# Two-layer transformer with latent and flow attention and mixture-of-experts blocks

A Trainium2 kernel in raw Bass, and a series of changes to it. Each change is traced through the code, then its result is given.

Each compute engine runs its own `Fori` loop over the 8 batch items, and `Signal.at(b, k)` turns a count within one trip into an absolute semaphore value. Layer 0 runs 74 attention steps, of which 72 start a head or a tile, and then 32 expert units, beside which the last attention stages finish; layer 1 runs 32 expert units with the flow attention spread between them. For an expert unit the tensor engine writes the gate to `ps` bank `u % 2` and the up projection to bank `2 + u % 2`. The scalar engine computes `Tanh` into `ffn_t`, the vector engine forms `ffn_g` and `ffn_gu` (Pool forms the odd `ffn_gu` of layer 1), and Pool applies the routing weight into one of four `ffn_h` slots. The tensor engine then accumulates the down projection in banks 4 and 5, and semaphore counts, with each engine's program order, keep the rotating slots in order.

## The inputs

The reference program's inputs, by name, type and shape:

~~~text
L0_attn_h_t: float32 [8, 1024, 128]
L0_attn_W_DQ: float32 [128, 32]
L0_attn_b_DQ: float32 [32]
L0_attn_W_UQ: float32 [32, 1024]
L0_attn_b_UQ: float32 [1024]
L0_attn_W_DKV: float32 [128, 32]
L0_attn_b_DKV: float32 [32]
L0_attn_W_UK: float32 [32, 1024]
L0_attn_b_UK: float32 [1024]
L0_attn_W_UV: float32 [32, 1024]
L0_attn_b_UV: float32 [1024]
L0_attn_W_QR: float32 [32, 256]
L0_attn_b_QR: float32 [256]
L0_attn_W_KR: float32 [128, 32]
L0_attn_b_KR: float32 [32]
L0_attn_W_O: float32 [1024, 128]
L0_attn_b_O: float32 [128]
L0_ffn_router_w: float32 [8, 128]
L0_ffn_w_gate: float32 [8, 256, 128]
L0_ffn_w_up: float32 [8, 256, 128]
L0_ffn_w_down: float32 [8, 128, 256]
L1_attn_qkv_w: float32 [384, 128]
L1_attn_qkv_b: float32 [384]
L1_attn_proj_w: float32 [128, 128]
L1_attn_proj_b: float32 [128]
L1_ffn_router_weight: float32 [8, 128]
L1_ffn_router_bias: float32 [8]
L1_ffn_gate_up_proj: float32 [8, 512, 128]
L1_ffn_gate_up_proj_bias: float32 [8, 512]
L1_ffn_down_proj: float32 [8, 128, 256]
L1_ffn_down_proj_bias: float32 [8, 128]
~~~

## The kernel

This version passes the check below. Parts that the changes do not touch are left out, as marked.

~~~python
from contextlib import ExitStack
import numpy as np
import concourse.bass as bass
from concourse import mybir
F32 = mybir.dt.float32
F32R = mybir.dt.float32r
ALU = mybir.AluOpType
ACT = mybir.ActivationFunctionType
X = mybir.AxisListType.X
P = 128
BATCH = 8
SEQ = 1024
NT = SEQ // P
D = 128
BANK = 512
HALVES = SEQ // BANK
LN_EPS = 1e-5
H0, DK, DC, DR = 8, 128, 32, 32
KD = DC + DR
SCALE = 1.0 / float(np.sqrt(DK + DR))
QUAD = P // DC
QUADS = H0 // QUAD
GROUPS = QUADS * NT
TILES = GROUPS * QUAD
STEPS = H0 + TILES
T_LAG = 2
INV_LAG = 1
VALUES_LAG = 3
SCALES_LAG = 7
SCALED_LAG = 8
OUTPUT_LAG = 9
ADDED_LAG = 10
ROUTER_STEP = 8
ROUTER_EXP_STEPS = (18, 20)
GATES_STEP = QUAD + NT * QUAD + 3
UNIT_STEP = STEPS + T_LAG
NORM_STATS = 8
NORM_VAR = 13
NORM_APPLY = 17
NEXT_TRANSPOSE = 25
NEXT_KEYS = 28
H1, D1 = 16, 8
EPS1 = 1e-6
E, F = 8, 256
FH = F // P
UNITS = E * FH * HALVES
JITTER2 = 0.02
TOP_K = 4
ALPHA, LIMIT = 1.702, 7.0
MINUS_INF = -3.0e38
FLOW_SIGMOID = 0
FLOW_SUMS = 2
FLOW_WEIGHTS = (3, 5, 7, 8)
FLOW_BIAS = 9
FLOW_SUMS2 = 10
FLOW_CONSERVED = (11, 13)
FLOW_ALLOC = 14
FLOW_VALUES = 15
FLOW_KV = 17
FLOW_OUT = 19
FLOW_PROJ = 22
DOWN_LAG = 3
DVE_STEPS = 54
DVE_STEPS_BEFORE = 3
POOL_STEPS = 2 * E + UNITS // 2
def step_of(t):
    return t + (t // (NT * QUAD) + 1) * QUAD
def use_of(w):
    quad, s = divmod(w, QUAD + NT * QUAD)
    if not 0 <= w < STEPS:
        return None, None
    return (quad * QUAD + s, None) if s < QUAD else (None, quad * NT * QUAD + s - QUAD)
def group_at(w, lag):
    t = use_of(w - lag)[1]
    return t // QUAD if t is not None and t % QUAD == QUAD - 1 else None
class Signal:
    def __init__(self, sem, per, start):
        self.sem, self.per, self.start = sem, per, start
    def at(self, b, k):
        return k if b is None else b.times(self.per) + (self.start + k)
class Sequence:
    def __init__(self, engine, index):
        self.engine, self.index, self.products = engine, index, {}
    def times(self, n):
        if n not in self.products:
            self.products[n] = self.engine.snap(self.index * n)
        return self.products[n]
def two_layer_kernel(nc, ins, out):
    with ExitStack() as ctx:
        def sb(name, shape, dt=F32):
            return ctx.enter_context(nc.sbuf_tensor(name, shape, dt))
        def signal(name, per=0, start=0):
            return Signal(ctx.enter_context(nc.semaphore(name)), per, start)
# ... lines 94 to 168 left out
        def prep(parts, *shape):
            n = int(np.prod(shape))
            v = room[0:parts, take[0]:take[0] + n]
            take[0] += n
            return v.rearrange("p (a b) -> p a b", a=shape[0]) if len(shape) > 1 else v
# ... lines 174 to 183 left out
        ps = ctx.enter_context(nc.psum_tensor("ps", [P, 8, BANK], F32))
        def banks(a, n=2):
            return ps[:, a:a + n, :].rearrange("p a b -> p (a b)")
# ... lines 187 to 269 left out
        ALL_WEIGHTS = 16 * (len(loads) + len(rows))
# ... lines 271 to 294 left out
        def _(pool):
# ... lines 296 to 313 left out
            def inverse_deviation(b, k):
                pool.wait_ge(var_ready.sem, var_ready.at(b, k))
                nc.gpsimd.tensor_tensor(rstd[:, :], var_eps[:, :], minus_half[:, :], ALU.pow
                                        ).then_inc(rstd_ready.sem, 1)
            inverse_deviation(None, 1)
            with pool.Fori(0, BATCH) as index:
                b = Sequence(pool, index)
                steps = 0
                for l in range(2):
                    if l == 1:
                        inverse_deviation(b, 2)
                    for u in range(UNITS):
                        e, c = u // (FH * HALVES), u % HALVES
                        if u == 0 or (u % (FH * HALVES) == 2 and e + 1 < E):
                            to = 0 if u == 0 else e + 1
                            if u == 0:
                                pool.wait_ge(rows_ready.sem, rows_ready.at(b, 32 * (l + 1)))
                            else:
                                pool.wait_ge(h_ready.sem, h_ready.at(b, l * UNITS + u))
                            pool.sem_inc(pool_carrier.sem, 1)
                            nc.gpsimd.partition_broadcast(
# ... lines 335 to 337 left out
                            pool.wait_ge(pool_step.sem, pool_step.at(b, steps))
                        if l == 1 and u % 2 == 1:
                            if u >= 3:
                                pool.wait_ge(h_ready.sem, h_ready.at(b, UNITS + u - 1))
                            pool.wait_ge(g_free.sem, g_free.at(b, UNITS + u + 1))
                            nc.gpsimd.tensor_tensor(ffn_gu[:, 1, :], ffn_g[:, u % 3, :], ffn_u[:, u % 3, :], ALU.mult
                                                    ).then_inc(pool_step.sem, 1)
                            steps += 1
                            pool.wait_ge(pool_step.sem, pool_step.at(b, steps))
                        else:
                            pool.wait_ge(gu_done.sem, gu_done.at(b, u + 1 if l == 0 else UNITS + u // 2 + 1))
                        if u >= 4:
                            pool.wait_ge(down_done.sem, down_done.at(b, l * UNITS + u - 3))
                        nc.gpsimd.tensor_tensor(ffn_h[u % 4], ffn_gu[:, u % 2, :],
                                                gate_bc[:, e % 2, c * BANK:(c + 1) * BANK], ALU.mult
                                                ).then_inc(h_ready.sem, 1)
                        if l == 0 and u == NORM_VAR + 1:
                            inverse_deviation(b, 1)
                assert steps == POOL_STEPS, steps
        @block.scalar
        def _(act):
            act.wait_ge(weights_in.sem, ALL_WEIGHTS)
            for l in range(2):
                nc.scalar.mul(w_down[l][:, :, :], w_down[l][:, :, :], 0.5).then_inc(prep_act.sem, 1)
            def copy_xT(b, l, before, bank):
                for c in range(2):
                    act.wait_ge(normT_ready.sem, normT_ready.at(b, before + c + 1))
                    nc.scalar.copy(xT[l][:, c * BANK:(c + 1) * BANK], ps[:, bank + c, :]).then_inc(xT_ready.sem, 1)
            def router_exp(b, k):
                act.wait_ge(shift_ready.sem, shift_ready.at(b, k + 1))
                src = r_c if k == 1 else r_a
                nc.scalar.activation(r_exp[:, k % 2, :, :], src[:, :, :], ACT.Exp).then_inc(r_exp_done.sem, 1)
            def copy_gatesT(b, l):
                act.wait_ge(gateT_mm.sem, gateT_mm.at(b, l + 1))
                nc.scalar.copy(gate_wT[:, :], banks(4)[0:E, :]).then_inc(gateT_ready.sem, 1)
            def experts_out(b, l):
                for c in range(HALVES):
                    act.wait_ge(down_done.sem, down_done.at(b, (l + 1) * UNITS))
                    nc.scalar.copy(y_T[:, c * BANK:(c + 1) * BANK], ps[:, 4 + c, :]).then_inc(yT_ready.sem, 1)
            copy_xT(None, 0, 0, 6)
            with act.Fori(0, BATCH) as index:
                b = Sequence(act, index)
                def query_high(h):
                    act.wait_ge(q_proj.sem, q_proj.at(b, h + 1))
                    nc.scalar.activation(q_parts[:, h % QUAD, 0, :], banks(2 * (h % 2)), ACT.Identity,
                                         bias=b_q[:, h:h + 1]).then_inc(q_high.sem, 1)
                def attention_step(w):
                    t = use_of(w - T_LAG)[1]
                    if t is not None:
                        act.wait_ge(pT_low.sem, pT_low.at(b, t + 1))
                        if t >= 2 * QUAD:
                            act.wait_ge(u_ready.sem, u_ready.at(b, t // QUAD - 1))
                        nc.scalar.copy(probsT[:, t % (2 * QUAD), 0:BANK], ps[:, 4, :]).then_inc(low_copied.sem, 1)
                    h, t = use_of(w)
                    if h is not None:
                        query_high(h)
                    if t is not None:
                        act.wait_ge(max_ready.sem, max_ready.at(b, t + 1))
                        if t >= 3:
                            act.wait_ge(pT_high.sem, pT_high.at(b, t - 2))
                        g = t // QUAD
                        if g >= 2 and t % QUAD == 0:
                            act.wait_ge(inv_ready.sem, inv_ready.at(b, g - 1))
                        nc.scalar.activation(probs[:, t % 3, :], banks(2 * (t % 2)), ACT.Exp,
                                             bias=neg_max[:, t % 4:t % 4 + 1],
                                             accum_out=row_sum[:, g % 2, t % QUAD:t % QUAD + 1]
                                             ).then_inc(exp_done.sem, 1)
                    if w in ROUTER_EXP_STEPS:
                        router_exp(b, ROUTER_EXP_STEPS.index(w))
                    if w == GATES_STEP + 1:
                        copy_gatesT(b, 0)
                    g = group_at(w, SCALES_LAG)
                    if g is not None:
                        act.wait_ge(u_ready.sem, u_ready.at(b, g + 1))
                        if g >= 2:
                            act.wait_ge(u_scaled.sem, u_scaled.at(b, g - 1))
                        nc.scalar.copy(scale_sb[:, g % 2, :], ps[:, 6 + g % 2, P:2 * P]).then_inc(scale_ready.sem, 1)
                for w in range(UNIT_STEP):
                    attention_step(w)
                for u in range(UNITS):
                    act.wait_ge(gu_ready.sem, gu_ready.at(b, u + 1))
                    if u >= 2:
                        act.wait_ge(g_free.sem, g_free.at(b, u - 1))
                    nc.scalar.activation(ffn_t[:, u % 2, :], ps[:, u % 2, :], ACT.Tanh, scale=0.5
                                         ).then_inc(tanh_done.sem, 1)
                    attention_step(UNIT_STEP + u)
                experts_out(b, 0)
                copy_xT(b, 1, 0, 4)
                router_exp(b, 2)
                copy_gatesT(b, 1)
                act.wait_ge(z_ready.sem, z_ready.at(b, NT))
                nc.scalar.activation(qkv[:, :, 0:2 * D], qkv[:, :, 0:2 * D], ACT.Tanh, scale=0.5
                                     ).then_inc(sig_tanh.sem, 1)
                for u in range(UNITS):
                    if u >= 3 and u % 2 == 1:
                        act.wait_ge(gu_done.sem, gu_done.at(b, UNITS + (u - 3) // 2 + 1))
                    elif u >= 3:
                        act.wait_ge(h_ready.sem, h_ready.at(b, UNITS + u - 2))
                    act.wait_ge(gu_ready.sem, gu_ready.at(b, UNITS + u + 1))
                    f = u // HALVES
                    nc.scalar.activation(ffn_u[:, u % 3, :], ps[:, 2 + u % 2, :], ACT.Identity,
                                         bias=b_up[:, f:f + 1]).then_inc(up_copied.sem, 1)
                    act.wait_ge(gate_lim.sem, gate_lim.at(b, u + 1))
                    if u >= 2:
                        act.wait_ge(g_free.sem, g_free.at(b, UNITS + u - 1))
                    nc.scalar.activation(ffn_t[:, u % 2, :], ffn_g[:, u % 3, :], ACT.Tanh, scale=0.5 * ALPHA
                                         ).then_inc(tanh_done.sem, 1)
                    if u in (FLOW_SUMS2, FLOW_SUMS2 + 1):
                        c = u - FLOW_SUMS2
                        act.wait_ge(qnT_mm.sem, qnT_mm.at(b, c + 1))
                        nc.scalar.copy(q_normT[:, c * BANK:(c + 1) * BANK], ps[:, 6, :]).then_inc(qnT_ready.sem, 1)
                    if u == FLOW_ALLOC:
                        act.wait_ge(conserved_ready.sem, conserved_ready.at(b, 1))
                        nc.scalar.activation(sink_alloc[:, :], conserved[:, 0, :], ACT.Tanh, scale=0.5
                                             ).then_inc(flow_act.sem, 1)
                        nc.scalar.activation(source_exp[:, :], conserved[:, 1, :], ACT.Exp).then_inc(flow_act.sem, 1)
                    if u == FLOW_OUT + 2:
                        for c in range(2):
                            act.wait_ge(headsT_mm.sem, headsT_mm.at(b, c + 1))
                            nc.scalar.copy(heads_outT[:, c * BANK:(c + 1) * BANK], ps[:, 6 + c, :]
                                           ).then_inc(headsT_ready.sem, 1)
                    if u == NEXT_TRANSPOSE + 1:
                        copy_xT(b, 0, 2, 6)
                experts_out(b, 1)
        @block.vector
        def _(dve):
            dve.wait_ge(weights_in.sem, ALL_WEIGHTS)
            dve.wait_ge(prep_mm.sem, 1)
            for h in range(H0):
                for half in range(2):
                    nc.vector.tensor_scalar(absorbed[:, h, half * KD:half * KD + DC],
                                            ps[0:DC + 1, 0, h * DC:(h + 1) * DC], SCALE, None, ALU.mult)
                    last = nc.vector.tensor_scalar(absorbed[:, h, half * KD + DC:(half + 1) * KD], q_rope[:, h, :],
                                                   SCALE, None, ALU.mult)
                last.then_inc(prep_sb.sem, 1)
            dve.wait_ge(prep_mm.sem, 2)
# ... lines 474 to 481 left out
            def link(ins, aggregates_next=False):
                count[0] += 1
                ins.then_inc(dve_step.sem, 1)
                dve.wait_ge(dve_step.sem, dve_step.at(b, count[0]))
                if aggregates_next:
                    nc.vector.memset(spare[:, 0:1], 0.0)
            def norm_stats(x, tiles):
                for n in tiles:
                    last = nc.vector.bn_stats(stats[:, n, :], x[:, n, :])
                return last
            def norm_variance():
                for n in range(NT):
                    last = nc.vector.bn_aggr(mean_var[:, n, :], stats[:, n, :])
                link(last)
                nc.vector.tensor_scalar(var_eps[:, :], mean_var[:, :, 1], LN_EPS, None, ALU.add
                                        ).then_inc(var_ready.sem, 1)
            def norm_apply(l, x, tiles):
                for n in tiles:
                    nc.vector.tensor_scalar(x_norm[l][:, n, :], x[:, n, :], mean_var[:, n, 0:1], rstd[:, n:n + 1],
                                            ALU.subtract, ALU.mult).then_inc(norm_ready.sem, 1)
            def make_keys():
                dve.wait_ge(k_proj.sem, k_proj.at(b, 1))
# ... lines 504 to 516 left out
            with dve.Fori(0, BATCH) as index:
                b, count[0] = Sequence(dve, index), 0
                def wide(v):
                    return v.unsqueeze(2).to_broadcast([P, NT, E])
                def ranks():
# ... lines 522 to 526 left out
                    link(nc.vector.tensor_tensor(pair_b, pair_b,
                                                 earlier[:, :, :].unsqueeze(1).to_broadcast([P, NT, E, E]), ALU.mult))
                    yield
                    link(nc.vector.tensor_tensor(pair_a, pair_a, pair_b, ALU.add))
# ... lines 531 to 533 left out
                def route_two():
# ... lines 535 to 543 left out
                    yield from ranks()
                    link(nc.vector.tensor_scalar(r_b[:, :, :], rank[:, :, :], 0.0, MINUS_INF, ALU.is_equal, ALU.mult))
                    yield
                    link(nc.vector.tensor_tensor(r_b[:, :, :], r_b[:, :, :], logits[:, :, :], ALU.add))
# ... lines 548 to 556 left out
                    for k, (top, total) in enumerate(((top1, r_s1), (top2, r_s2))):
# ... lines 558 to 561 left out
                        link(nc.vector.scalar_tensor_tensor(r_e[:, :, :], r_e[:, :, :], JITTER2, gate_w[:, :, :],
                                                            ALU.mult, ALU.add))
                        yield
                        dve.wait_ge(r_exp_done.sem, r_exp_done.at(b, k + 1))
                        link(nc.vector.scalar_tensor_tensor(r_e[:, :, :], r_e[:, :, :], 0.0, r_exp[:, k, :, :],
                                                            ALU.is_ge, ALU.mult))
                        yield
                        link(nc.vector.tensor_reduce(total[:, :], r_e[:, :, :], X, ALU.add))
# ... lines 570 to 572 left out
                    link(nc.vector.scalar_tensor_tensor(r_e[:, :, :], rank[:, :, :], 0.0, wide(r_s1[:, :]),
                                                        ALU.is_equal, ALU.mult))
                    yield
                    link(nc.vector.scalar_tensor_tensor(r_d[:, :, :], rank[:, :, :], 1.0, wide(r_s2[:, :]),
                                                        ALU.is_equal, ALU.mult))
                    yield
                    nc.vector.tensor_tensor(gate_w[:, :, :], r_e[:, :, :], r_d[:, :, :], ALU.add
                                            ).then_inc(gate_ready.sem, 1)
                    yield
                def route_four():
# ... lines 583 to 593 left out
                    link(nc.vector.scalar_tensor_tensor(r_e[:, :, :], rank[:, :, :], TOP_K - 0.5, r_exp[:, 0, :, :],
                                                        ALU.is_lt, ALU.mult))
                    yield
                    link(nc.vector.tensor_reduce(r_s1[:, :], r_e[:, :, :], X, ALU.add))
                    link(nc.vector.reciprocal(r_s1[:, :], r_s1[:, :]))
                    nc.vector.tensor_tensor(gate_w[:, :, :], r_e[:, :, :], wide(r_s1[:, :]), ALU.mult
                                            ).then_inc(gate_ready.sem, 1)
                    yield
# ... lines 602 to 608 left out
                def attention_step(w):
                    h, t = use_of(w)
                    if h is not None:
                        dve.wait_ge(q_high.sem, q_high.at(b, h + 1))
                        nc.vector.scalar_tensor_tensor(
                            q_parts[:, h % QUAD, 1, :], banks(2 * (h % 2)), b_q[:, h:h + 1],
                            q_parts[:, h % QUAD, 0, :].bitcast(F32), ALU.add, ALU.subtract).then_inc(q_ready.sem, 1)
                    if t is not None:
                        dve.wait_ge(scores_ready.sem, scores_ready.at(b, t + 1))
                        if t >= 4:
                            dve.wait_ge(exp_done.sem, exp_done.at(b, t - 3))
                        nc.vector.tensor_reduce(neg_max[:, t % 4:t % 4 + 1], banks(2 * (t % 2)), X, ALU.max,
                                                negate=True).then_inc(max_ready.sem, 1)
                    if ROUTER_STEP <= w < GATES_STEP:
                        next(route, None)
                    t = use_of(w - T_LAG)[1]
                    if t is not None:
                        dve.wait_ge(pT_high.sem, pT_high.at(b, t + 1))
                        if t >= 2 * QUAD:
                            dve.wait_ge(u_ready.sem, u_ready.at(b, t // QUAD - 1))
                        nc.vector.tensor_copy(probsT[:, t % (2 * QUAD), BANK:SEQ], ps[:, 5, :]
                                              ).then_inc(high_copied.sem, 1)
                    g = group_at(w, INV_LAG)
                    if g is not None:
                        dve.wait_ge(exp_done.sem, exp_done.at(b, (g + 1) * QUAD))
                        if g >= 2:
                            dve.wait_ge(u_ready.sem, u_ready.at(b, g - 1))
                        nc.vector.reciprocal(inv_sum[:, g % 2, :], row_sum[:, g % 2, :]).then_inc(inv_ready.sem, 1)
                    g = group_at(w, SCALED_LAG)
                    if g is not None:
                        dve.wait_ge(scale_ready.sem, scale_ready.at(b, g + 1))
                        if g >= 2:
                            dve.wait_ge(o_ready.sem, o_ready.at(b, g - 1))
                        nc.vector.tensor_tensor(o_latent[:, g % 2, :], ps[:, 6 + g % 2, 0:P],
                                                scale_sb[:, g % 2, :], ALU.mult).then_inc(u_scaled.sem, 1)
                    g = group_at(w, ADDED_LAG)
                    if g is not None:
                        n = g % NT
                        dve.wait_ge(o_ready.sem, o_ready.at(b, g + 1))
                        if g >= NT:
                            dve.wait_ge(o_added.sem, o_added.at(b, g - NT + 1))
                        nc.vector.tensor_tensor(x_mid[:, n, :], x_mid[:, n, :],
                                                ps[:, 6 + g % 2, 2 * P:3 * P], ALU.add
                                                ).then_inc(o_added.sem, 1)
                for w in range(UNIT_STEP):
                    attention_step(w)
                    if w == 0:
                        dve.wait_ge(latent_mm.sem, latent_mm.at(b, 1))
                        next(route)
                        nc.vector.tensor_tensor(latent[:, :, :],
                                                ps[:, 5, 0:NT * DC].rearrange("p (n c) -> p n c", c=DC),
                                                b_dkv[:, :].unsqueeze(1).to_broadcast([P, NT, DC]), ALU.add
                                                ).then_inc(latent_ready.sem, 1)
                    if w == 2:
                        dve.wait_ge(y_stored.sem, y_stored.at(b, 0))
                        nc.vector.tensor_tensor(x_mid[:, :, :], x_in[:, :, :],
                                                b_o[:, :].unsqueeze(1).to_broadcast([P, NT, D]), ALU.add
                                                ).then_inc(x_taken.sem, 1)
                        dve.wait_ge(x_taken.sem, x_taken.at(b, 1))
                    if w == GATES_STEP:
                        assert next(route, "end") == "end"
                for u in range(UNITS):
                    dve.wait_ge(tanh_done.sem, tanh_done.at(b, u + 1))
                    nc.vector.scalar_tensor_tensor(ffn_g[:, u % 3, :], ffn_t[:, u % 2, :], 1.0, ps[:, u % 2, :],
                                                   ALU.add, ALU.mult).then_inc(g_free.sem, 1)
                    dve.wait_ge(g_free.sem, g_free.at(b, u + 1))
                    if u >= 2:
                        dve.wait_ge(h_ready.sem, h_ready.at(b, u - 1))
                    nc.vector.tensor_tensor(ffn_gu[:, u % 2, :], ffn_g[:, u % 3, :], ps[:, 2 + u % 2, :], ALU.mult
                                            ).then_inc(gu_done.sem, 1)
                    attention_step(UNIT_STEP + u)
                    if NORM_STATS <= u < NORM_STATS + NT // 2:
                        k = u - NORM_STATS
                        if k == 0:
                            dve.wait_ge(x_loaded.sem, x_loaded.at(b, 16))
                        last = norm_stats(x_in, (2 * k, 2 * k + 1))
                        if k == NT // 2 - 1:
                            link(last, aggregates_next=True)
                    if u == NORM_VAR:
                        norm_variance()
                    if NORM_APPLY <= u < NORM_APPLY + NT // 2:
                        k = u - NORM_APPLY
                        if k == 0:
                            dve.wait_ge(rstd_ready.sem, rstd_ready.at(b, 1))
                        norm_apply(0, x_in, (2 * k, 2 * k + 1))
                dve.wait_ge(o_added.sem, o_added.at(b, GROUPS))
                experts_add(0)
                for c in range(2):
                    dve.wait_ge(y_added.sem, y_added.at(b, c + 1))
                    last = norm_stats(x_mid, range(4 * c, 4 * c + 4))
# ... lines 699 to 710 left out
                def heads(x):
                    return x.rearrange("p n (h d) -> p n h d", d=D1)
                def per_head(x):
                    return x.rearrange("p (n h) -> p n h", n=NT).unsqueeze(3).to_broadcast([P, NT, H1, D1])
                def flow(dst, x, total):
                    link(nc.vector.scalar_tensor_tensor(tmp, x, EPS1, total.unsqueeze(1).to_broadcast([P, NT, D]),
                                                        ALU.add, ALU.mult))
                    link(nc.vector.tensor_reduce(dst, tmp.rearrange("p n (h d) -> p (n h) d", d=D1), X, ALU.add))
                def flow_step(u):
                    if u == FLOW_SIGMOID:
                        dve.wait_ge(sig_tanh.sem, sig_tanh.at(b, 1))
                        nc.vector.tensor_scalar(qkv[:, :, 0:2 * D], qkv[:, :, 0:2 * D], 0.5, 0.5, ALU.mult, ALU.add
                                                ).then_inc(qk_ready.sem, 1)
                    if u == FLOW_WEIGHTS[0]:
# ... lines 725 to 729 left out
                    if u == FLOW_WEIGHTS[2]:
                        link(nc.vector.reciprocal(inv_flow[:, :, :], inv_flow[:, :, :]))
                        nc.vector.tensor_tensor(heads(weighted[:, :, 0:D]), heads(q), per_head(inv_flow[:, 0, :]),
                                                ALU.mult)
                    if u == FLOW_WEIGHTS[3]:
                        nc.vector.tensor_tensor(heads(weighted[:, :, D:2 * D]), heads(k), per_head(inv_flow[:, 1, :]),
                                                ALU.mult).then_inc(weighted_ready.sem, 1)
                    if u == FLOW_BIAS:
                        dve.wait_ge(norm_ready.sem, norm_ready.at(b, 2 * NT))
# ... lines 739 to 749 left out
                    if u == FLOW_VALUES:
                        dve.wait_ge(flow_act.sem, flow_act.at(b, 1))
                        link(nc.vector.tensor_scalar(sink_alloc[:, :], sink_alloc[:, :], 0.5, 0.5, ALU.mult, ALU.add))
                        dve.wait_ge(flow_act.sem, flow_act.at(b, 2))
                        nc.vector.tensor_tensor(heads(v_comp), heads(v), per_head(source_exp[:, :]), ALU.mult
                                                ).then_inc(v_ready.sem, 1)
                    if u == FLOW_KV + 1:
# ... lines 757 to 760 left out
                        link(nc.vector.scalar_tensor_tensor(kv[:, :], ps[:, 6, 0:D], float(SEQ),
                                                            same_head[:, :, :].rearrange("p h d -> p (h d)"),
                                                            ALU.mult, ALU.mult))
                        nc.vector.tensor_tensor(kv[:, :].rearrange("p (h d) -> p h d", d=D1),
                                                kv[:, :].rearrange("p (h d) -> p h d", d=D1),
                                                source_inv[:, :].unsqueeze(2).to_broadcast([P, H1, D1]), ALU.mult
                                                ).then_inc(kv_ready.sem, 1)
                    if u == FLOW_OUT + 1:
                        for c in range(2):
                            dve.wait_ge(heads_mm.sem, heads_mm.at(b, c + 1))
                            half = slice(4 * c, 4 * c + 4)
                            nc.vector.tensor_tensor(heads(heads_out[:, half, :]),
                                                    ps[:, 6 + c, :].rearrange("p (n h d) -> p n h d", n=4, d=D1),
                                                    per_head(sink_alloc[:, :])[:, half, :, :], ALU.mult
                                                    ).then_inc(heads_ready.sem, 1)
                    if u == FLOW_PROJ + 1:
                        for c in range(2):
                            dve.wait_ge(proj_mm.sem, proj_mm.at(b, c + 1))
                            nc.vector.tensor_tensor(
                                x_mid[:, 4 * c:4 * c + 4, :], x_mid[:, 4 * c:4 * c + 4, :],
                                ps[:, 6 + c, :].rearrange("p (n d) -> p n d", d=D), ALU.add
                            ).then_inc(proj_added.sem, 1)
                for u in range(UNITS):
                    f = u // HALVES
                    dve.wait_ge(gu_ready.sem, gu_ready.at(b, UNITS + u + 1))
                    if u >= 4 and u % 2 == 0:
                        dve.wait_ge(h_ready.sem, h_ready.at(b, UNITS + u - 2))
                    nc.vector.tensor_scalar(ffn_g[:, u % 3, :], ps[:, u % 2, :], b_gate[:, f:f + 1], LIMIT,
                                            ALU.add, ALU.min).then_inc(gate_lim.sem, 1)
                    dve.wait_ge(up_copied.sem, up_copied.at(b, u + 1))
                    nc.vector.tensor_scalar(ffn_u[:, u % 3, :], ffn_u[:, u % 3, :], 1.0 + LIMIT, 1.0 - LIMIT,
                                            ALU.min, ALU.max)
                    dve.wait_ge(tanh_done.sem, tanh_done.at(b, UNITS + u + 1))
                    nc.vector.scalar_tensor_tensor(ffn_g[:, u % 3, :], ffn_t[:, u % 2, :], 1.0, ffn_g[:, u % 3, :],
                                                   ALU.add, ALU.mult).then_inc(g_free.sem, 1)
                    if u % 2 == 0:
                        dve.wait_ge(g_free.sem, g_free.at(b, UNITS + u + 1))
                        if u >= 2:
                            dve.wait_ge(h_ready.sem, h_ready.at(b, UNITS + u - 1))
                        nc.vector.tensor_tensor(ffn_gu[:, 0, :], ffn_g[:, u % 3, :], ffn_u[:, u % 3, :], ALU.mult
                                                ).then_inc(gu_done.sem, 1)
                    flow_step(u)
                make_keys()
                dve.wait_ge(proj_added.sem, proj_added.at(b, 2))
                experts_add(1)
                assert count[0] == DVE_STEPS, count[0]
        @block.tensor
        def _(pe):
            pe.wait_ge(weights_in.sem, ALL_WEIGHTS)
            pe.wait_ge(pool_consts.sem, 9)
            for h in range(H0):
                mm = nc.tensor.matmul(ps[0:DC + 1, 0, h * DC:(h + 1) * DC], uq_T[:, h, :], uk_T[:, h, :],
                                      start=True, stop=True)
            mm.then_inc(prep_mm.sem, 1)
            for h in range(H0):
# ... lines 816 to 843 left out
            def router(b, l, bank, column):
                for n in range(NT):
                    mm = nc.tensor.matmul(ps[:, bank, column + n * E:column + (n + 1) * E],
                                          xT[l][:, n * P:(n + 1) * P], w_router[l][:, :], start=True, stop=True)
                mm.then_inc(logits_mm.sem, 1)
            def gates_transpose(b, l):
                pe.wait_ge(gate_ready.sem, gate_ready.at(b, l + 1))
                for n in range(NT):
                    mm = nc.tensor.transpose(ps[0:E, 4 + n // 4, (n % 4) * P:(n % 4 + 1) * P], gate_w[:, n, :],
                                             ident[:, :])
                mm.then_inc(gateT_mm.sem, 1)
            def experts(b, l, beside):
                def gate_up(u):
                    f, c = u // HALVES, u % HALVES
                    if u >= 2:
                        if l == 0:
                            pe.wait_ge(gu_done.sem, gu_done.at(b, u - 1))
                        else:
                            pe.wait_ge(gate_lim.sem, gate_lim.at(b, u - 1))
                            pe.wait_ge(up_copied.sem, up_copied.at(b, u - 1))
                    tokens = xT[l][:, c * BANK:(c + 1) * BANK]
                    nc.tensor.matmul(ps[:, u % 2, :], w_gate[l][:, f * P:(f + 1) * P], tokens, start=True, stop=True)
                    nc.tensor.matmul(ps[:, 2 + u % 2, :], w_up[l][:, f * P:(f + 1) * P], tokens, start=True, stop=True
                                     ).then_inc(gu_ready.sem, 1)
                def down(u):
                    f, c = u // HALVES, u % HALVES
                    pe.wait_ge(h_ready.sem, h_ready.at(b, l * UNITS + u + 1))
                    nc.tensor.matmul(ps[:, 4 + c, :], w_down[l][:, f, :], ffn_h[u % 4], start=(l == 0 and f == 0),
                                     stop=(f == E * FH - 1)).then_inc(down_done.sem, 1)
                def down_biases():
                    pe.wait_ge(gateT_ready.sem, gateT_ready.at(b, 2))
                    for c in range(HALVES):
                        nc.tensor.matmul(ps[:, 4 + c, :], b_down[:, :], gate_wT[:, c * BANK:(c + 1) * BANK],
                                         start=True, stop=False)
                if l == 0:
                    pe.wait_ge(low_copied.sem, low_copied.at(b, TILES))
                    pe.wait_ge(high_copied.sem, high_copied.at(b, TILES))
                if l == 1:
                    gate_up(0)
                    for n in range(NT):
                        if n >= 2:
                            pe.wait_ge(z_ready.sem, z_ready.at(b, n - 1))
                        nc.tensor.matmul(ps[:, 6 + n % 2, 0:3 * D], xT[1][:, n * P:(n + 1) * P], w_qkv[:, :],
                                         start=True, stop=True).then_inc(qkv_mm.sem, 1)
                    gate_up(1)
                    gates_transpose(b, 1)
                for u in range(UNITS + DOWN_LAG):
                    if u < UNITS and not (l == 1 and u < 2):
                        gate_up(u)
                    if u < UNITS:
                        beside(u)
                    if l == 1 and u == DOWN_LAG:
                        down_biases()
                    if u >= DOWN_LAG:
                        down(u - DOWN_LAG)
                for n in range(NT):
                    if n % 4 == 0:
                        pe.wait_ge(yT_ready.sem, yT_ready.at(b, 2 * l + n // 4 + 1))
                    mm = nc.tensor.transpose(ps[:, n // 4, (n % 4) * P:(n % 4 + 1) * P], y_T[:, n * P:(n + 1) * P],
                                             ident[:, :])
                    if n % 4 == 3:
                        mm.then_inc(y_mm.sem, 1)
            transpose_norm(None, 0, 6)
            key_projection(None, 0)
            with pe.Fori(0, BATCH) as index:
                b = Sequence(pe, index)
                def scores(t):
                    j, n = t % QUAD, (t // QUAD) % NT
                    if t == 0:
                        pe.wait_ge(keys_ready.sem, keys_ready.at(b, 0))
                    if n == 0:
                        pe.wait_ge(q_ready.sem, q_ready.at(b, (t // (NT * QUAD)) * QUAD + j + 1))
                    for c in range(HALVES):
                        for part in range(2):
                            mm = nc.tensor.matmul(ps[:, 2 * (t % 2) + c, :], q_parts[:, j, part, n * P:(n + 1) * P],
                                                  keys[:, c * BANK:(c + 1) * BANK], start=(part == 0),
                                                  stop=(part == 1))
                    mm.then_inc(scores_ready.sem, 1)
                def transpose_probs(t):
                    pe.wait_ge(exp_done.sem, exp_done.at(b, t + 1))
                    for c, (copied, done) in enumerate(((low_copied, pT_low), (high_copied, pT_high))):
                        if t >= 1:
                            pe.wait_ge(copied.sem, copied.at(b, t))
                        if t == 0 and c == 1:
                            pe.wait_ge(latent_ready.sem, latent_ready.at(b, 1))
                        if t == NT * QUAD:
# ... lines 930 to 953 left out
                def output(g):
                    pe.wait_ge(u_scaled.sem, u_scaled.at(b, g + 1))
                    nc.tensor.matmul(ps[:, 6 + g % 2, 2 * P:3 * P], o_latent[:, g % 2, :], w_o[:, g // NT, :],
                                     start=True, stop=True).then_inc(o_ready.sem, 1)
                def queries(h):
                    for c in range(HALVES):
                        mm = nc.tensor.matmul(ps[:, 2 * (h % 2) + c, :], w_q[:, h, :],
                                              xT[0][:, c * BANK:(c + 1) * BANK], start=True, stop=True)
                    mm.then_inc(q_proj.sem, 1)
                def attention_step(w):
                    before_h, before_t = use_of(w - 2)
                    if w == 0:
                        pe.wait_ge(y_added.sem, y_added.at(b, 0))
                    elif w == 1:
                        pass
                    elif w < STEPS and before_h is not None:
                        pe.wait_ge(q_ready.sem, q_ready.at(b, before_h + 1))
                    elif w < STEPS:
                        pe.wait_ge(exp_done.sem, exp_done.at(b, before_t + 1))
                    h, t = use_of(w)
                    if h is not None:
                        queries(h)
                    if w == 0:
                        for n in range(NT):
                            mm = nc.tensor.matmul(ps[:, 5, n * DC:(n + 1) * DC], xT[0][:, n * P:(n + 1) * P],
                                                  w_dkv[:, :], start=True, stop=True)
                        mm.then_inc(latent_mm.sem, 1)
                        router(b, 0, 5, NT * DC)
                    if t is not None:
                        scores(t)
                    t = use_of(w - T_LAG)[1]
                    if t is not None:
                        transpose_probs(t)
                    if w == GATES_STEP:
                        pe.wait_ge(low_copied.sem, low_copied.at(b, NT * QUAD))
                        pe.wait_ge(high_copied.sem, high_copied.at(b, NT * QUAD))
                        gates_transpose(b, 0)
                    g = group_at(w, OUTPUT_LAG)
                    if g is not None:
                        output(g)
                    for i in range(4):
                        g = group_at(w, VALUES_LAG + i)
                        if g is not None:
                            values(g, i)
# ... lines 998 to 1061 left out
def kernel(**inputs):
    import concourse.bacc as _bacc
    from concourse.bass_utils import run_bass_kernel_spmd as _run
    def get(name):
        return np.asarray(inputs[name])
    def head_T(w, heads):
        return w.reshape(w.shape[0], heads, -1).transpose(2, 1, 0)
    def stack(w, bias):
        return np.concatenate([w, bias[None, :]], axis=0)
# ... lines 1071 to 1075 left out
    def up(w):
        return w.transpose(2, 0, 1).reshape(D, E * F)
    def down(w):
        return w.transpose(2, 0, 1).reshape(FH, P, E, D).transpose(1, 2, 0, 3).reshape(P, E * FH, D)
    def column(bias):
        return bias.reshape(E * FH, P).T
# ... lines 1082 to 1115 left out
    ins = {k[3:]: nc.dram_tensor(k, v.shape, mybir.dt.from_np(v.dtype), kind="ExternalInput").ap()
           for k, v in arrays.items()}
    out = nc.dram_tensor("out", (BATCH, SEQ, D), F32, kind="ExternalOutput").ap()
# ... lines 1119 to 1123 left out
~~~

## The check

Each version is built for the chip and then run in the instruction-level simulator with its race detector on. The run must end, and the outputs must be finite and agree with the reference within bounds. A version can fail by a data race (a PSUM bank conflict among them), a semaphore race, a deadlock, NaN or inf, wrong values, a read of memory that it has not written, or a refusal by the build. The simulator fills memory that was never written with NaN and refuses most reads of bytes that still belong to an earlier tile.

## Change 1, to the kernel above

This one passes the check and is taken as given; a later change starts from it.

~~~diff
--- before.py
+++ after.py
@@ -780,16 +780,22 @@
                                 x_mid[:, 4 * c:4 * c + 4, :], x_mid[:, 4 * c:4 * c + 4, :],
                                 ps[:, 6 + c, :].rearrange("p (n d) -> p n d", d=D), ALU.add
                             ).then_inc(proj_added.sem, 1)
-                for u in range(UNITS):
+                def limit(u):
                     f = u // HALVES
                     dve.wait_ge(gu_ready.sem, gu_ready.at(b, UNITS + u + 1))
                     if u >= 4 and u % 2 == 0:
                         dve.wait_ge(h_ready.sem, h_ready.at(b, UNITS + u - 2))
+                    elif u >= 3 and u % 2 == 1:
+                        dve.wait_ge(gu_done.sem, gu_done.at(b, UNITS + (u - 3) // 2 + 1))
                     nc.vector.tensor_scalar(ffn_g[:, u % 3, :], ps[:, u % 2, :], b_gate[:, f:f + 1], LIMIT,
                                             ALU.add, ALU.min).then_inc(gate_lim.sem, 1)
                     dve.wait_ge(up_copied.sem, up_copied.at(b, u + 1))
                     nc.vector.tensor_scalar(ffn_u[:, u % 3, :], ffn_u[:, u % 3, :], 1.0 + LIMIT, 1.0 - LIMIT,
                                             ALU.min, ALU.max)
+                limit(0)
+                for u in range(UNITS):
+                    if u + 1 < UNITS:
+                        limit(u + 1)
                     dve.wait_ge(tanh_done.sem, tanh_done.at(b, UNITS + u + 1))
                     nc.vector.scalar_tensor_tensor(ffn_g[:, u % 3, :], ffn_t[:, u % 2, :], 1.0, ffn_g[:, u % 3, :],
                                                    ALU.add, ALU.mult).then_inc(g_free.sem, 1)
~~~

## Change 2, on top of change 1

~~~diff
--- before.py
+++ after.py
@@ -893,15 +893,15 @@
                                          start=True, stop=True).then_inc(qkv_mm.sem, 1)
                     gate_up(1)
                     gates_transpose(b, 1)
-                for u in range(UNITS + DOWN_LAG):
+                for u in range(UNITS + 2):
                     if u < UNITS and not (l == 1 and u < 2):
                         gate_up(u)
                     if u < UNITS:
                         beside(u)
-                    if l == 1 and u == DOWN_LAG:
+                    if l == 1 and u == 2:
                         down_biases()
-                    if u >= DOWN_LAG:
-                        down(u - DOWN_LAG)
+                    if u >= 2:
+                        down(u - 2)
                 for n in range(NT):
                     if n % 4 == 0:
                         pe.wait_ge(yT_ready.sem, yT_ready.at(b, 2 * l + n // 4 + 1))
~~~

The change makes `experts` issue `down` and `down_biases` two units behind `gate_up` instead of `DOWN_LAG`, and shortens the loop to match. Two things are to be checked: whether `h_ready` for unit `u - 2` can arrive without any work that the tensor engine issues after `down(u - 2)`, and whether `down_biases` still opens banks 4 and 5 after `gate_wT` is copied and before layer 1's first `down`.

`down(u - 2)` is issued in iteration `u`, after `gate_up(u)`. In layer 1, the vector product of unit `u - 2` follows `limit(u - 1)`, which needs `gate_up(u - 1)`, issued one iteration before. `up_copied` for unit `u - 1` needs `gu_done` or `h_ready` of unit `u - 4`. Pool's write of `ffn_h[(u - 2) % 4]` for unit `u - 2` waits for `down_done` through unit `u - 6`. In layer 0, `gu_done` of unit `u - 2` needs its tanh and `gate_up(u - 2)`. All of that tensor work precedes `down(u - 2)`, and 34 iterations still give 32 `down_done` increments per layer.

`gates_transpose(b, 1)` writes banks 4 and 5 before the loop. `down_biases` waits for `gateT_ready` at 2, which `copy_gatesT(b, 1)` posts from its copy into `gate_wT`. `gate_up(2)` has by then waited for `up_copied` 1, queued after that copy on the scalar engine. The `start=True` matmuls run at `u == 2` ahead of `down(0)`, and layer 1's `down` has `start` false. The Trainium skill's TensorE page says matmuls complete in program order, so every `down` adds onto the biases.

Verdict: it passes the check.

Result: the version passed the check.

## Change 3, on top of change 2

~~~diff
--- before.py
+++ after.py
@@ -780,22 +780,16 @@
                                 x_mid[:, 4 * c:4 * c + 4, :], x_mid[:, 4 * c:4 * c + 4, :],
                                 ps[:, 6 + c, :].rearrange("p (n d) -> p n d", d=D), ALU.add
                             ).then_inc(proj_added.sem, 1)
-                def limit(u):
+                for u in range(UNITS):
                     f = u // HALVES
                     dve.wait_ge(gu_ready.sem, gu_ready.at(b, UNITS + u + 1))
                     if u >= 4 and u % 2 == 0:
                         dve.wait_ge(h_ready.sem, h_ready.at(b, UNITS + u - 2))
-                    elif u >= 3 and u % 2 == 1:
-                        dve.wait_ge(gu_done.sem, gu_done.at(b, UNITS + (u - 3) // 2 + 1))
                     nc.vector.tensor_scalar(ffn_g[:, u % 3, :], ps[:, u % 2, :], b_gate[:, f:f + 1], LIMIT,
                                             ALU.add, ALU.min).then_inc(gate_lim.sem, 1)
                     dve.wait_ge(up_copied.sem, up_copied.at(b, u + 1))
                     nc.vector.tensor_scalar(ffn_u[:, u % 3, :], ffn_u[:, u % 3, :], 1.0 + LIMIT, 1.0 - LIMIT,
                                             ALU.min, ALU.max)
-                limit(0)
-                for u in range(UNITS):
-                    if u + 1 < UNITS:
-                        limit(u + 1)
                     dve.wait_ge(tanh_done.sem, tanh_done.at(b, UNITS + u + 1))
                     nc.vector.scalar_tensor_tensor(ffn_g[:, u % 3, :], ffn_t[:, u % 2, :], 1.0, ffn_g[:, u % 3, :],
                                                    ALU.add, ALU.mult).then_inc(g_free.sem, 1)
~~~

The change removes `limit` and puts the layer-1 clamps back in the unit loop, just before the same unit's `tanh_done` wait, while `down` stays two units behind `gate_up`. Two things are to be checked: whether every reader of an `ffn_g` slot has finished before the clamp of unit `u` rewrites it without the `gu_done` wait, and whether the waits on `h_ready`, `gu_ready` and `gate_lim` form no cycle.

Slot `u % 3` was last used by unit `u - 3`, and its tanh read ended before that unit's product, which waits for `tanh_done`. For even `u` from 4 the last reader is Pool's odd-unit multiply. The clamp waits for `h_ready` at `UNITS + u - 2`, and Pool posts unit `u - 3` there after waiting on `pool_step` for that multiply. For odd `u` from 3 the last reader is the vector multiply of even unit `u - 3`. In the preceding iteration, even unit `u - 1` waits for `h_ready` at `UNITS + u - 2`, and Pool posts unit `u - 3` there only after that multiply's `gu_done`. At `u = 3` the count is `UNITS + 1`, unit 0. Both parities are read out.

The clamp of `u` needs `gate_up(u)` and `h_ready` through `u - 3`. `gate_up(u)` needs `gate_lim` and `up_copied` through unit `u - 2`, and stands behind `down(u - 3)`. That `down` needs `h_ready` of `u - 3`, whose Pool write needs `down_done` through `u - 7`. Each of these chains ends at a lower unit, so these waits close no circle.

Verdict: it passes the check.

Result: the version passed the check.

## Change 4, to the kernel above

~~~diff
--- before.py
+++ after.py
@@ -429,18 +429,16 @@
                 nc.scalar.activation(qkv[:, :, 0:2 * D], qkv[:, :, 0:2 * D], ACT.Tanh, scale=0.5
                                      ).then_inc(sig_tanh.sem, 1)
                 for u in range(UNITS):
-                    if u >= 3 and u % 2 == 1:
-                        act.wait_ge(gu_done.sem, gu_done.at(b, UNITS + (u - 3) // 2 + 1))
-                    elif u >= 3:
-                        act.wait_ge(h_ready.sem, h_ready.at(b, UNITS + u - 2))
+                    if u >= 2 and u % 2 == 0:
+                        act.wait_ge(gu_done.sem, gu_done.at(b, UNITS + u // 2))
+                    elif u >= 2:
+                        act.wait_ge(h_ready.sem, h_ready.at(b, UNITS + u - 1))
                     act.wait_ge(gu_ready.sem, gu_ready.at(b, UNITS + u + 1))
                     f = u // HALVES
-                    nc.scalar.activation(ffn_u[:, u % 3, :], ps[:, 2 + u % 2, :], ACT.Identity,
+                    nc.scalar.activation(ffn_u[:, u % 2, :], ps[:, 2 + u % 2, :], ACT.Identity,
                                          bias=b_up[:, f:f + 1]).then_inc(up_copied.sem, 1)
                     act.wait_ge(gate_lim.sem, gate_lim.at(b, u + 1))
-                    if u >= 2:
-                        act.wait_ge(g_free.sem, g_free.at(b, UNITS + u - 1))
-                    nc.scalar.activation(ffn_t[:, u % 2, :], ffn_g[:, u % 3, :], ACT.Tanh, scale=0.5 * ALPHA
+                    nc.scalar.activation(ffn_t[:, u % 2, :], ffn_g[:, u % 2, :], ACT.Tanh, scale=0.5 * ALPHA
                                          ).then_inc(tanh_done.sem, 1)
                     if u in (FLOW_SUMS2, FLOW_SUMS2 + 1):
                         c = u - FLOW_SUMS2
@@ -669,7 +667,7 @@
                         assert next(route, "end") == "end"
                 for u in range(UNITS):
                     dve.wait_ge(tanh_done.sem, tanh_done.at(b, u + 1))
-                    nc.vector.scalar_tensor_tensor(ffn_g[:, u % 3, :], ffn_t[:, u % 2, :], 1.0, ps[:, u % 2, :],
+                    nc.vector.scalar_tensor_tensor(ffn_g[:, u % 2, :], ffn_t[:, u % 2, :], 1.0, ps[:, u % 2, :],
                                                    ALU.add, ALU.mult).then_inc(g_free.sem, 1)
                     dve.wait_ge(g_free.sem, g_free.at(b, u + 1))
                     if u >= 2:
~~~

The change uses `u % 2` in the scalar engine's layer-1 `ffn_u` and `ffn_g` indices and one layer-0 vector write, retargets the `gu_done` and `h_ready` waits, and drops a `g_free` wait. Two things are to be checked: whether all engines name the same `ffn_g` and `ffn_u` slots for each unit, and whether `ffn_t` of unit `u - 2` has been read before layer 1's `Tanh` overwrites it.

In layer 0 the vector engine now fills `ffn_g[:, u % 2, :]`, slots 0 and 1, and its product still reads `ffn_g[:, u % 3, :]`. Units 0 and 1 agree. Unit 2 refills slot 0, which is ordered: its `tanh_done` needs `gu_ready` 3, and `gate_up(2)` waits for `gu_done` 1. The product then waits for `g_free` 3 and reads slot 2. The vector writes that name slot 2 stand in the layer-1 loop, later in the same trip, so in the first trip this read meets unwritten memory. A chip would multiply leftover bytes. Layer 1 holds a second mismatch: at unit 2 the scalar engine uses slot 0 of `ffn_u` and `ffn_g`, the vector engine slot 2. Layer 0 comes first.

`ffn_t` of unit `u - 2` is read by the product that posts `g_free`. For even `u` from 2, `gu_done` at `UNITS + u // 2` covers unit `u - 2`, whose multiply waited for that `g_free`. For odd `u` from 3, `h_ready` at `UNITS + u - 1` covers unit `u - 2`, whose Pool multiply also waited for it. This place holds; the unwritten slot 2 decides.

Verdict: it reads memory that it has not written, or goes out of bounds.

Result: the version read memory that it had not written, or went out of bounds.

~~~text
RuntimeError: Attempt to read data for sbuf tensor ffn_g (id: 50) accessed memory that's uninitialized
~~~
